# A change to a kernel

A Trainium2 kernel in raw Bass for eight cores. Each change is traced through the code before it is run; then its result is given, and at the end why.

## The inputs

From the reference program:

~~~python
kernel_name = 'mk_sandwich_d1_jaxref_1024_ff3187'
def setup_inputs(seed: int = 0):
    np.random.seed(seed)
    _w = jnp.asarray
    def _L0_attn_setup():
        import jax, jax.numpy as jnp
        import numpy as np
        B, S, H, HS, BLK = (4, 4096, 16, 1024, 64)
        D = HS // H
        key = jax.random.key(seed)
        ks = jax.random.split(key, 7)
        s = np.float32(1.0 / np.sqrt(HS))
        return {'hidden_states': jax.random.normal(ks[0], (B, S, HS), jnp.float32), 'Wq': jax.random.normal(ks[1], (HS, HS), jnp.float32) * s, 'bq': jax.random.normal(ks[2], (HS,), jnp.float32) * s, 'Wk': jax.random.normal(ks[3], (HS, HS), jnp.float32) * s, 'bk': jax.random.normal(ks[4], (HS,), jnp.float32) * s, 'Wv': jax.random.normal(ks[5], (HS, HS), jnp.float32) * s, 'bv': jax.random.normal(ks[6], (HS,), jnp.float32) * s}
    _L0_attn_in = _L0_attn_setup()
    def _L0_ffn_setup():
        import jax, jax.numpy as jnp
        import numpy as np
        DIM = 1024
        HIDDEN = 3072
        SCALE = 1.0 / 127.0
        def _dequant(w_int, dtype):
            return w_int.astype(dtype) * jnp.asarray(SCALE, dtype)
        key = jax.random.key(seed)
        k_x, k_g, k_u, k_d = jax.random.split(key, 4)
        x = jax.random.normal(k_x, (4, 2048, DIM), dtype=jnp.float32)
        w_gate = jax.random.randint(k_g, (HIDDEN, DIM), -127, 128, dtype=jnp.int32)
        w_up = jax.random.randint(k_u, (HIDDEN, DIM), -127, 128, dtype=jnp.int32)
        w_down = jax.random.randint(k_d, (DIM, HIDDEN), -127, 128, dtype=jnp.int32)
        return {'x': x, 'w_gate': w_gate, 'w_up': w_up, 'w_down': w_down}
    _L0_ffn_in = _L0_ffn_setup()
    _d = {
        "L0_attn_hidden_states": _L0_attn_in["hidden_states"],
        "L0_attn_Wq": _L0_attn_in["Wq"],
        "L0_attn_bq": _L0_attn_in["bq"],
        "L0_attn_Wk": _L0_attn_in["Wk"],
        "L0_attn_bk": _L0_attn_in["bk"],
        "L0_attn_Wv": _L0_attn_in["Wv"],
        "L0_attn_bv": _L0_attn_in["bv"],
        "L0_ffn_w_gate": _L0_ffn_in["w_gate"],
        "L0_ffn_w_up": _L0_ffn_in["w_up"],
        "L0_ffn_w_down": _L0_ffn_in["w_down"],
    }
    _x0 = _d["L0_attn_hidden_states"]
    _d["L0_attn_hidden_states"] = jax.random.normal(jax.random.fold_in(jax.random.key(seed), 1), (8, 4096, 1024), dtype=_x0.dtype)
    del _x0
    return _d
~~~

## The kernel

This version passes the check below.

~~~python
import numpy as np
import concourse.bass as bass
import concourse.mybir as mybir
from concourse.bass_utils import run_bass_kernel_spmd
F32 = mybir.dt.float32
BF16 = mybir.dt.bfloat16
I32 = mybir.dt.int32
AF = mybir.ActivationFunctionType
ALU = mybir.AluOpType
S = 4096
DM = 1024
H = 16
FF = 3072
NT = S // 128
NCH = S // 512
NU = 8
NHC = FF // 128
QSCALE = 0.125
DQ = float(np.float32(1.0 / 127.0))
S2 = DQ * DQ
EPS = 1e-5
VW = H * 65
BAND = [(2, 0, 0, 1, 1, 4), (2, 1, 0, 3, 5, 3), (2, 1, 3, -1, 0, 1),
        (3, 0, 0, 2, 3, 4), (3, 1, 0, 4, 7, 1), (3, 1, 1, 0, 0, 3)]
BW = 21 * 64
PW = 2 * (512 + 512 + BW)
WHERE = {(0, -1): 576, (0, 0): 1088, (0, 1): 0, (1, 0): 1216, (1, 1): 128, (1, 2): 640,
         (2, 1): 256, (2, 2): 768, (2, 3): 320, (3, 2): 896, (3, 3): 448, (3, 4): 960}
WQKV, MID, KV, PQ, TOP = 0, 49152, 98304, 147456, 172032
class Eng:
    def __init__(self, e, sem):
        self.e, self.sem, self.n, self.seen = e, sem, 0, {}
    def sig(self, instr):
        instr.then_inc(self.sem, 1)
        self.n += 1
        return self.sem, self.n
    def need(self, *tokens):
        for t in tokens:
            if t is not None and self.seen.get(id(t[0]), 0) < t[1]:
                self.e.wait_ge(t[0], t[1])
                self.seen[id(t[0])] = t[1]
class Dma:
    def __init__(self, nc, name):
        self.sem, self.n = nc.alloc_semaphore(name), 0
    def sig(self, instr):
        instr.then_inc(self.sem, 16)
        self.n += 16
        return self.sem, self.n
def build_nc():
    nc = bass.Bass("TRN2", target_bir_lowering=False)
    def dram_in(name, shape, dtype):
        return nc.dram_tensor(name, shape, dtype, kind="ExternalInput").ap()
    x_in = dram_in("x_in", [S, DM], F32)
    wq_d = dram_in("wq", [NU, 128, 1024], F32)
    wk_d = dram_in("wk", [NU, 128, 1024], F32)
    wv_d = dram_in("wv", [2, 128, 4096], F32)
    bq_d = dram_in("bq", [128, NU], F32)
    bk_d = dram_in("bk", [128, NU], F32)
    bv_d = dram_in("bv", [1, DM], F32)
    wgT_d = dram_in("wgT", [NHC, 128, 1024], I32)
    wuT_d = dram_in("wuT", [NHC, 128, 1024], I32)
    wdT_d = dram_in("wdT", [NHC, 128, 1024], I32)
    out_d = nc.dram_tensor("out", [S, DM], F32, kind="ExternalOutput").ap()
    attn_d = nc.dram_tensor("attn_d", [S, DM], F32, kind="Internal").ap()
    x1_d = nc.dram_tensor("x1_d", [S, DM], F32, kind="Internal").ap()
    wgb_d = nc.dram_tensor("wgb_d", [NHC, 128, 1024], BF16, kind="Internal").ap()
    wub_d = nc.dram_tensor("wub_d", [NHC, 128, 1024], BF16, kind="Internal").ap()
    wdb_d = nc.dram_tensor("wdb_d", [NHC, 128, 1024], BF16, kind="Internal").ap()
    te, dv, ac, po, sy = nc.tensor, nc.vector, nc.scalar, nc.gpsimd, nc.sync
    TE = Eng(te, nc.alloc_semaphore("s_te"))
    DV = Eng(dv, nc.alloc_semaphore("s_dv"))
    AC = Eng(ac, nc.alloc_semaphore("s_ac"))
    PO = Eng(po, nc.alloc_semaphore("s_po"))
    SY = Eng(sy, None)
    base = (nc.sbuf_base + 31) // 32 * 32
    def at(name, off, cols, dtype):
        return nc.alloc_sbuf_tensor_at(name, [128, cols], dtype, offset=base + off)
    wk_sb = at("wk_sb", WQKV, 8192, BF16)
    wv_sb = at("wv_sb", WQKV + 16384, 8192, BF16)
    wq_sb = at("wq_sb", WQKV + 32768, 8192, BF16)
    xTs = [at("xT%d" % i, MID + o, 4096, BF16) for i, o in enumerate((0, 32768, 8192))]
    xst = at("xst", MID + 16384, 3 * DM, F32)
    xn = at("xn", MID + 28672, 2 * DM, BF16)
    bv_rep = at("bv_rep", MID + 40960, DM, F32)
    qg = at("qg", MID + 45056, 1024, BF16)
    kg = at("kg", MID + 47104, 1024, BF16)
    kt = at("kt", KV, 3 * 4096, BF16)
    v_sb = at("v_sb", KV + 24576, 11 * VW, BF16)
    pb = at("pb", PQ, 2 * PW, BF16)
    qb = at("qb", PQ + 4 * PW, 2 * 512, BF16)
    wst = at("wst", TOP, 4 * 1024, F32)
    gacc = at("gacc", TOP + 8192, VW, F32)
    ast = at("ast", TOP + 32768, 3 * 512, F32)
    wg_sb = at("wg_sb", WQKV, NHC * 1024, BF16)
    wu_sb = at("wu_sb", MID, NHC * 1024, BF16)
    wd_sb = at("wd_sb", KV, NHC * 1024, BF16)
    hsw = at("hsw", PQ, NHC * 512, BF16)
    x2T = at("x2T", TOP, 2 * 4096, BF16)
    xx = at("xx", TOP + 16384, 2 * DM, F32)
    attn = at("attn", TOP + 24576, DM, F32)
    xn2 = at("xn2", TOP + 28672, DM, BF16)
    sgb = at("sgb", TOP + 30720, 2 * 512, BF16)
    x1r = at("x1r", TOP + 34816, DM, F32)
    ident = at("ident_sb", TOP + 38912, 128, BF16)
    small = at("small", TOP + 39168, 160, F32)
    bqs, bk = small[:, 0:8], small[:, 8:16]
    mhalf = small[:, 16:17]
    rzs = [small[:, 17 + i * 8:25 + i * 8] for i in range(3)]
    def st_(k):
        return small[:, 49 + k * 12:61 + k * 12]
    def mv_(k):
        return small[:, 109 + k * 2:111 + k * 2]
    def sc_(k, i):
        return small[:, 119 + k * 4 + i:120 + k * 4 + i]
    ps = nc.alloc_psum_tensor("ps", [128, 8 * 512], F32)
    rot, pc, psS = ps[:, 0:1024], ps[:, 1024:2048], ps[:, 2048:4096]
    gp, upp, yp = ps[:, 0:1024], ps[:, 1024:2048], ps[:, 2048:4096]
    tok = {}
    def stats(k, src, scale):
        st, mv = st_(k), mv_(k)
        dv.bn_stats(st[:, 0:6], src[:, 0:512])
        DV.need(DV.sig(dv.bn_stats(st[:, 6:12], src[:, 512:1024])))
        DV.need(DV.sig(dv.bn_aggr(mv, st)))
        t = DV.sig(dv.tensor_scalar(sc_(k, 0), mv[:, 1:2], scale, EPS, ALU.mult, ALU.add))
        PO.need(t, tok["mhalf"])
        return PO.sig(po.tensor_tensor(sc_(k, 1), sc_(k, 0), mhalf, ALU.pow))
    def normalise(k, out, src):
        return DV.sig(dv.tensor_scalar(out, src, mv_(k)[:, 0:1], sc_(k, 1),
                                       ALU.subtract, ALU.mult))
    d_x = [Dma(nc, "d_x%d" % i) for i in range(6)]
    d_xt = [Dma(nc, "d_xt%d" % i) for i in range(4)]
    d_wk = [Dma(nc, "d_wk%d" % i) for i in range(4)]
    d_wq = [Dma(nc, "d_wq%d" % i) for i in range(4)]
    d_wv = [Dma(nc, "d_wv%d" % i) for i in range(2)]
    d_small, d_pc = Dma(nc, "d_small"), Dma(nc, "d_pc")
    d_bv = Dma(nc, "d_bv")
    d_as = [Dma(nc, "d_as%d" % i) for i in range(3)]
    def x_at(t):
        if t in (3, 4, 5):
            return (xx[:, 0:DM], xx[:, DM:2 * DM], attn[:])[t - 3]
        return xst[:, (t % 3) * DM:(t % 3 + 1) * DM]
    def x_load(t):
        SY.need(tok.get(("xn", t - 6 if t < 9 else t - 3)))
        tok["x", t] = d_x[t if t < 6 else t % 3].sig(sy.dma_start(
            x_at(t), x_in[t * 128:(t + 1) * 128, :]))
    for t in range(4):
        x_load(t)
    d_ws = [Dma(nc, "d_ws%d" % i) for i in range(4)]
    for u in range(4):
        tok["wst", u] = d_ws[u].sig(sy.dma_start(wst[:, u * 1024:(u + 1) * 1024], wk_d[u]))
    for t in (4, 5):
        x_load(t)
    tok["mhalf"] = DV.sig(dv.memset(mhalf, -0.5))
    PO.need(PO.sig(po.memset(ident[:], 1.0)))
    tok["id"] = PO.sig(po.affine_select(ident[:], ident[:], [[-1, 128]], ALU.is_equal, 0.0,
                                        base=0, channel_multiplier=1))
    for i in range(2):
        zeros = pb[:, i * PW + 2048:(i + 1) * PW].rearrange("p (h e) -> p h e", h=2)
        po.memset(zeros[:, :, 0:1280].rearrange("p h (g e) -> p h g e", g=4)[:, :, :, 0:64], 0.0)
        po.memset(zeros[:, :, 1280:BW], 0.0)
    tok["ones"] = PO.sig(po.memset(v_sb[:, 64:11 * VW:65], 1.0))
    def w_load(name, d_w, w_sb, w_d, i):
        tok[name, 2 * i] = tok[name, 2 * i + 1] = d_w[i].sig(po.dma_start(
            w_sb[:, i * 2048:(i + 1) * 2048].rearrange("p (u e) -> p u e", u=2),
            w_d[2 * i:2 * i + 2].rearrange("u p e -> p u e")))
    def wk_cast(u):
        AC.need(tok["wst", u])
        tok["wk", u] = AC.sig(ac.activation(wk_sb[:, u * 1024:(u + 1) * 1024],
                                            wst[:, u * 1024:(u + 1) * 1024], AF.Identity))
    def wk_load(i):
        w_load("wk", d_wk, wk_sb, wk_d, i)
    def wq_load(i):
        w_load("wq", d_wq, wq_sb, wq_d, i)
    def wv_load(n):
        tok["wv", n] = d_wv[n].sig(po.dma_start(wv_sb[:, n * 4096:(n + 1) * 4096], wv_d[n]))
    d_small.sig(ac.dma_start(bqs, bq_d))
    t_small = d_small.sig(ac.dma_start(bk, bk_d))
    tok["bv"] = d_bv.sig(ac.dma_start(bv_rep[:], bv_d.to_broadcast([128, DM])))
    AC.need(tok["mhalf"])
    ac.activation(sc_(0, 3), mhalf, AF.Exp)
    def ln1_a(t):
        DV.need(tok["x", t], tok.get(("xn", t - 2)))
        tok["r0", t] = stats(3 + t % 2, x_at(t), 1.0)
    def ln1_b(t):
        DV.need(tok["r0", t], tok.get(("xTr", t - 2)))
        tok["xn", t] = normalise(3 + t % 2, xn[:, (t % 2) * DM:(t % 2 + 1) * DM], x_at(t))
        if t < 3:
            x_load(t + 6)
        elif 6 <= t < NT - 3:
            x_load(t + 3)
    def xT_tile(t):
        return xTs[t // 4 % 3].rearrange("p (d k) -> p d k", d=8)[
            :, :, t % 4 * 128:(t % 4 + 1) * 128]
    def xT_dma(t):
        SY.need(tok["xn", t], tok.get(("qmm", t // 4 - 3)))
        tok["xT", t] = tok["xTr", t] = d_xt[t % 4].sig(sy.dma_start_transpose(
            xT_tile(t), xn[:, (t % 2) * DM:(t % 2 + 1) * DM]))
    def xT_pe(t):
        bank = psS[:, (t % 4) * 512:(t % 4 + 1) * 512].bitcast(BF16)
        TE.need(tok["xn", t], tok["id"], tok.get(("xT", t - 4)))
        for d in range(8):
            mm = te.transpose(bank[:, d * 128:(d + 1) * 128],
                              xn[:, (t % 2) * DM + d * 128:(t % 2) * DM + (d + 1) * 128], ident[:])
        tok["xTr", t] = t_t = TE.sig(mm)
        AC.need(t_t)
        tok["xT", t] = AC.sig(ac.activation(
            xT_tile(t), bank.rearrange("p (d k) -> p d k", d=8), AF.Identity))
    rot_free, rot_n = [None, None], [0]
    def rot_bank():
        b = rot_n[0] % 2
        rot_n[0] += 1
        TE.need(rot_free[b])
        return b, rot[:, b * 512:(b + 1) * 512]
    def v_slot(t):
        return 10 if t == 0 else (t - 1) % 10
    def xT_sl(c, dc, lo, w):
        return xTs[c % 3][:, dc * 512 + lo:dc * 512 + lo + w]
    def q_buf(c, u):
        o = (c * NU + u) % 2 * 512
        return qb[:, o:o + 512]
    def qk_group(c, u, name, w_sb, between=None):
        b, bank = rot_bank()
        TE.need(tok[name, u], *(tok["xT", 4 * c + j] for j in range(4)))
        for dc in range(8):
            if dc == 4 and between is not None:
                between()
            mm = te.matmul(bank, w_sb[:, u * 1024 + dc * 128:u * 1024 + (dc + 1) * 128],
                           xT_sl(c, dc, 0, 512), start=(dc == 0), stop=(dc == 7))
        return b, bank, TE.sig(mm)
    def k_group(c, u):
        b, bank, t = qk_group(c, u, "wk", wk_sb)
        AC.need(t, t_small)
        o = (c % 3) * 4096 + u * 512
        if c == 0:
            ac.activation(kg[:, u * 128:(u + 1) * 128], bank[:, 0:128], AF.Identity,
                          bias=bk[:, u:u + 1], scale=1.0)
        rot_free[b] = tok["k", c, u] = AC.sig(ac.activation(
            kt[:, o:o + 512], bank, AF.Identity, bias=bk[:, u:u + 1], scale=1.0))
    def q_group(c, u, between=None):
        b, bank, t = qk_group(c, u, "wq", wq_sb, between)
        tok["qmm", c] = t
        DV.need(t, tok["bqs"])
        if c == 0:
            dv.tensor_scalar(qg[:, u * 128:(u + 1) * 128], bank[:, 0:128],
                             QSCALE, bqs[:, u:u + 1], ALU.mult, ALU.add)
        rot_free[b] = tok["q", c, u] = DV.sig(dv.tensor_scalar(
            q_buf(c, u), bank, QSCALE, bqs[:, u:u + 1],
            ALU.mult, ALU.add))
    def v_group(c, j, n):
        t = 4 * c + j
        b, bank = rot_bank()
        TE.need(tok["wv", n], tok["xT", t])
        for dc in range(8):
            mm = te.matmul(bank, xT_sl(c, dc, j * 128, 128),
                           wv_sb[:, n * 4096 + dc * 512:n * 4096 + (dc + 1) * 512],
                           start=(dc == 0), stop=(dc == 7))
        t_v = TE.sig(mm)
        tok["vmm", c] = t_v
        DV.need(t_v, tok["bv"], tok["ones"])
        o = v_slot(t) * VW + n * 520
        rot_free[b] = tok["v", t, n] = DV.sig(dv.tensor_tensor(
            v_sb[:, o:o + 520].rearrange("p (h e) -> p h e", e=65)[:, :, 0:64],
            bank.rearrange("p (h e) -> p h e", e=64),
            bv_rep[:, n * 512:(n + 1) * 512].rearrange("p (h e) -> p h e", e=64), ALU.add))
    def k_tile(k, u, h):
        if k == 0:
            return kg[h * 64:h * 64 + 64, u * 128:u * 128 + 128]
        o = (k // 4 % 3) * 4096 + u * 512 + (k % 4) * 128
        return kt[h * 64:h * 64 + 64, o:o + 128]
    def v_tile(t, u, h):
        o = v_slot(t) * VW + (2 * u + h) * 65
        return v_sb[:, o:o + 65]
    def p_unit(c, u, i):
        o = (c * NU + u) % 2 * PW + i * 1024
        return pb[:, o:o + 1024].rearrange("p (h e) -> p h e", h=2)
    def p_band(c, u):
        o = (c * NU + u) % 2 * PW + 2048
        return pb[:, o:o + 2 * BW].rearrange("p (h e) -> p h e", h=2)
    def p_groups(c, u, i):
        o = (i - 2) * 640 + 64
        return p_band(c, u)[:, :, o:o + 640].rearrange("p h (g e) -> p h g e", g=2)[:, :, :, 0:256]
    s_free = [None, None]
    def scores(c, u, i, buf):
        TE.need(s_free[buf], tok["k", c, u], tok["q", c, u], tok["q", 0, u])
        if i == 3 and c + 1 < NCH:
            TE.need(tok["k", c + 1, u])
        sp = psS[:, buf * 1024:(buf + 1) * 1024]
        q = q_buf(c, u)
        if i == 0:
            pieces = [(j * 128, 4 * c + j, qg[:, u * 128:(u + 1) * 128], 128) for j in range(4)]
        elif i == 1:
            pieces = [(0, 0, q, 512)]
        else:
            pieces = [(g * 256 + b * 64, 4 * c + k, q[:, qf * 64:(qf + n) * 64], n * 64)
                      for unit, g, b, k, qf, n in BAND if unit == i and 0 < 4 * c + k < NT]
        for col, k, qs, w in pieces:
            for h in (0, 1):
                mm = te.matmul(sp[:, h * 512 + col:h * 512 + col + w], k_tile(k, u, h),
                               qs[h * 64:h * 64 + 64, :], start=True, stop=True)
        tok["s", c, u] = t_s = TE.sig(mm)
        AC.need(t_s)
        if i < 2:
            s_free[buf] = tok["p", c, u, i] = AC.sig(ac.activation(
                p_unit(c, u, i), sp.rearrange("p (h e) -> p h e", h=2), AF.Exp))
            return
        pg, sg = p_groups(c, u, i), sp.rearrange("p (h g e) -> p h g e", h=2, g=2)
        lo = min(p[0] for p in pieces if p[0] >= 256) - 256
        hi = max(p[0] + p[3] for p in pieces) - 256
        for a, b in ((0, lo), (hi, 256)):
            if a < b:
                ac.activation(pg[:, :, 0, a:b], sg[:, :, 0, a:b], AF.Exp)
        s_free[buf] = tok["p", c, u, i] = AC.sig(ac.activation(
            pg[:, :, :, lo:hi], sg[:, :, :, lo:hi], AF.Exp))
        for row, col in ((64, 0), (0, 192)):
            PO.need(tok["p", c, u, i], (PO.sem, PO.n))
            tok["m", c, u] = PO.sig(po.memset(pg[row:row + 64, :, :, col:col + 64], 0.0))
            PO.need(tok["m", c, u])
    as_n = [0]
    def to_attn(n, heads, src, dst):
        par = as_n[0] % 3
        as_n[0] += 1
        w = n * heads
        rz = rzs[par][:, 0:w].rearrange("p (h t) -> p h t", h=heads)
        DV.need(tok.get(("as", par)), tok.get(("ns", par)))
        DV.need(DV.sig(dv.reciprocal(rz, src[:, :, :, 64])))
        a = ast[:, par * 512:par * 512 + w * 64]
        tok["ns", par] = t_n = DV.sig(dv.tensor_tensor(
            a.rearrange("p (t h e) -> p h t e", h=heads, e=64), src[:, :, :, 0:64],
            rz.rearrange("p h (t o) -> p h t o", o=1).to_broadcast([128, heads, n, 64]), ALU.mult))
        SY.need(t_n)
        tok["as", par] = d_as[par].sig(sy.dma_start(
            dst, a.rearrange("p (t e) -> p t e", t=n)))
        return t_n
    def pv(c, u):
        TE.need(tok.get("ctx"), tok["p", c, u, 1], tok["m", c, u])
        TE.need(*(tok["v", t, u // 4] for t in range(max(4 * c - 1, 0), min(4 * c + 5, NT))),
                tok["v", 0, u // 4])
        j0 = 1 if c == 0 else 0
        for h in (0, 1):
            for j in range(j0, 4):
                o = pc[:, h * 512 + j * 65:h * 512 + (j + 1) * 65]
                keys = [k for k in (j - 1, j, j + 1) if 0 < 4 * c + k < NT]
                te.matmul(o, p_unit(c, u, 1)[:, h, j * 128:(j + 1) * 128], v_tile(0, u, h),
                          start=True, stop=False)
                for k in keys:
                    w = WHERE[j, k]
                    mm = te.matmul(o, p_band(c, u)[:, h, w:w + 128], v_tile(4 * c + k, u, h),
                                   start=False, stop=(k == keys[-1]))
            for j in range(4):
                mm = te.matmul(pc[:, h * 512 + 260:h * 512 + 325],
                               p_unit(c, u, 0)[:, h, j * 128:(j + 1) * 128],
                               v_tile(4 * c + j, u, h), start=(j == 0), stop=(j == 3))
        DV.need(TE.sig(mm))
        src = pc.rearrange("p (h x) -> p h x", h=2)[:, :, j0 * 65:260].rearrange(
            "p h (t e) -> p h t e", e=65)
        to_attn(4 - j0, 2, src, attn_d.rearrange("(t p) e -> p t e", p=128)[
            :, 4 * c + j0:4 * c + 4, u * 128:(u + 1) * 128])
        tok["attn", c] = tuple(tok.get(("as", i)) for i in range(3))
        part = pc.rearrange("p (h x) -> p h x", h=2)[:, :, 260:325]
        g = gacc[:, u * 130:(u + 1) * 130].rearrange("p (h e) -> p h e", h=2)
        if c == 0:
            ins = dv.tensor_copy(g, part)
        else:
            DV.need(tok["g", c - 1, u])
            ins = dv.tensor_tensor(g, part, g, ALU.add)
        tok["ctx"] = tok["g", c, u] = DV.sig(ins)
    order = [1, 2, 3, 4, 5, 6, 7, 0]
    tiles = [4 * c + j for c in order for j in range(4)]
    d_at, d_xt2 = Dma(nc, "d_at"), [Dma(nc, "d_xt2%d" % i) for i in range(4)]
    d_xx = [Dma(nc, "d_xx%d" % i) for i in range(2)]
    d_xs = [Dma(nc, "d_xs%d" % i) for i in range(2)]
    def ln_load(i):
        t = tiles[i]
        SY.need(*tok["attn", t // 4])
        SY.need(tok.get(("x1", i - 1)), tok.get(("xfree", i - 2)), tok.get(("x1st", i - 2)))
        tok["at", i] = d_at.sig(sy.dma_start(attn[:], attn_d[t * 128:(t + 1) * 128, :]))
        tok["xx", i] = d_xx[i % 2].sig(sy.dma_start(
            xx[:, (i % 2) * DM:(i % 2 + 1) * DM], x_in[t * 128:(t + 1) * 128, :]))
    def ln_b(i):
        DV.need(tok["at", i])
        tok["r1", i] = stats(0, attn, 1.0)
    def ln_c(i):
        t = tiles[i]
        xs = xx[:, (i % 2) * DM:(i % 2 + 1) * DM]
        DV.need(tok["r1", i], tok["xx", i])
        DV.need(normalise(0, attn[:], attn[:]))
        tok["x1", i] = DV.sig(dv.tensor_add(xs, xs, attn[:]))
        PO.need(tok["x1", i])
        tok["x1st", i] = d_xs[i % 2].sig(po.dma_start(x1_d[t * 128:(t + 1) * 128, :], xs))
    def ln_d(i):
        DV.need(tok["x1", i])
        tok["r2", i] = stats(1, xx[:, (i % 2) * DM:(i % 2 + 1) * DM], 1.0)
    def ln_e(i):
        n, j = i // 4, i % 4
        DV.need(tok["r2", i], tok.get(("x2T", i - 1)))
        tok["xfree", i] = normalise(1, xn2[:], xx[:, (i % 2) * DM:(i % 2 + 1) * DM])
        SY.need(tok["xfree", i], tok.get(("gu", n - 2)))
        if n == 1:
            SY.need(tok["gdone"])
        tok["x2T", i] = d_xt2[j].sig(sy.dma_start_transpose(
            x2T[:, (n % 2) * 4096:(n % 2 + 1) * 4096].rearrange(
                "p (d k) -> p d k", d=8)[:, :, j * 128:(j + 1) * 128], xn2[:]))
    ln_steps = (ln_b, ln_c, ln_d, ln_e)
    casts = [(w[i], wb[i]) for w, wb in ((wgT_d, wgb_d), (wuT_d, wub_d), (wdT_d, wdb_d))
             for i in range(NHC)]
    d_wf = [Dma(nc, "d_wf%d" % i) for i in range(NHC // 2)]
    d_wd = [Dma(nc, "d_wd%d" % i) for i in range(NHC // 2)]
    def ffn_load(i, w_sb, w_d, d):
        return d[i].sig(po.dma_start(
            w_sb[:, i * 2048:(i + 1) * 2048].rearrange("p (u e) -> p u e", u=2),
            w_d[2 * i:2 * i + 2].rearrange("u p e -> p u e")))
    def gate_up_load(i):
        ffn_load(i, wg_sb, wgb_d, d_wf)
        tok["wf", i] = ffn_load(i, wu_sb, wub_d, d_wf)
    w_turn = {2: ((wk_load, 2),), 3: ((wk_load, 3),), 4: ((wv_load, 0),), 5: ((wv_load, 1),),
              6: ((wq_load, 0), (wq_load, 1)), 7: ((wq_load, 2), (wq_load, 3))}
    for t in range(9):
        for load, i in w_turn.get(t, ()):
            load(i)
        if t == 1:
            ln1_b(0)
        if t < 8:
            ln1_a(t)
        if t >= 2:
            ln1_b(t - 1)
        if t < 4:
            wk_cast(t)
        if t >= 1:
            xT_pe(t - 1)
        if t >= 4:
            k_group(0, t - 4)
    DV.need(t_small)
    tok["bqs"] = DV.sig(dv.tensor_scalar(bqs, bqs, QSCALE, None, ALU.mult))
    for u in range(5):
        k_group(1, u)
    for c in (0, 1):
        for u in range(5, NU):
            k_group(c, u)
    for n in range(2):
        for j in range(4):
            v_group(0, j, n)
    q_group(0, 0)
    slots = [(c, u) for c in range(NCH) for u in range(NU)]
    v_order = [(0, 0), (1, 0), (2, 0), (0, 1), (1, 1), (2, 1), (3, 0), (3, 1)]
    for n, (c, u) in enumerate(slots):
        more = c + 1 < NCH
        scores(c, u, 0, 0)
        scores(c, u, 1, 1)
        if more and c > 0:
            k_group(c + 1, u)
        few = c in (0, NCH - 1) and n + 1 < len(slots)
        if few:
            q_group(*slots[n + 1], lambda: scores(c, u, 2, 0))
            scores(c, u, 3, 1)
        elif n + 1 < len(slots):
            q_group(*slots[n + 1])
        if n >= 1:
            pv(*slots[n - 1])
        if not few:
            scores(c, u, 2, 0)
            scores(c, u, 3, 1)
        if more:
            v_group(c + 1, *v_order[u])
        if c + 2 < NCH:
            t = 4 * (c + 2)
            for f, j in (((ln1_a, 0),), ((ln1_b, 0), (xT_dma, 0), (ln1_a, 1)),
                         ((ln1_b, 1), (xT_dma, 1)), ((ln1_a, 2),),
                         ((ln1_b, 2), (xT_dma, 2), (ln1_a, 3)),
                         ((ln1_b, 3), (xT_dma, 3)), (), ())[u]:
                f(t + j)
        if 3 <= c < 7 and u == 0 or n == 61:
            ln_load(c - 3)
        if 3 <= c < 7 and 2 <= u < 6:
            ln_steps[u - 2](c - 3)
        for w, wb in casts[max(n - 8, 0) * 3 // 2:max(n - 7, 0) * 3 // 2]:
            tok["cast"] = d_pc.sig(po.dma_start(wb, w))
        if not more:
            PO.need(tok["cast"], tok["k", 7, 7], tok["vmm", 7], tok["qmm", 6], tok["xT", NT - 1])
            gate_up_load(u)
    d_xr, d_out, d_end = Dma(nc, "d_xr"), Dma(nc, "d_out"), Dma(nc, "d_end")
    def y_load(i):
        t = tiles[i]
        SY.need(tok.get(("out", i - 1)), tok["x1st", i])
        return d_xr.sig(sy.dma_start(x1r[:], x1_d[t * 128:(t + 1) * 128, :]))
    def y_scale():
        DV.need(DV.sig(dv.tensor_scalar(sc_(2, 2), sc_(2, 1), S2, None, ALU.mult)))
        return DV.sig(dv.scalar_tensor_tensor(sc_(2, 3), mv_(2)[:, 0:1], -1.0, sc_(2, 2),
                                              ALU.mult, ALU.mult))
    def y_tail(i):
        t = tiles[i]
        ys = yp[:, (i % 2) * 1024:(i % 2 + 1) * 1024]
        t_x1 = y_load(i)
        DV.need(tok["y", i])
        DV.need(stats(2, ys, S2 * S2))
        AC.need(y_scale())
        t_n = AC.sig(ac.activation(ys, ys, AF.Identity, bias=sc_(2, 3), scale=sc_(2, 2)))
        DV.need(t_n, t_x1)
        tok["yf", i] = DV.sig(dv.tensor_add(x1r[:], x1r[:], ys))
        PO.need(tok["yf", i])
        tok["out", i] = d_out.sig(po.dma_start(out_d[t * 128:(t + 1) * 128, :], x1r[:]))
    def y_last(i):
        t = tiles[i]
        ys = yp[:, (i % 2) * 1024:(i % 2 + 1) * 1024]
        t_x1 = y_load(i)
        st, mv = st_(2), mv_(2)
        for half in (0, 1):
            cols = slice(half * 512, (half + 1) * 512)
            for hc in range(NHC):
                mm = te.matmul(ys[:, cols], hsw[:, hc * 512 + 384:(hc + 1) * 512],
                               wd_sb[:, hc * DM + half * 512:hc * DM + (half + 1) * 512],
                               start=(hc == 0), stop=(hc == NHC - 1))
            DV.need(TE.sig(mm))
            t_st = DV.sig(dv.bn_stats(st[:, half * 6:half * 6 + 6], ys[:, cols]))
        DV.need(t_st)
        DV.need(DV.sig(dv.bn_aggr(mv, st)))
        PO.need(DV.sig(dv.tensor_scalar(sc_(2, 0), mv[:, 1:2], S2 * S2, EPS, ALU.mult, ALU.add)))
        DV.need(PO.sig(po.tensor_tensor(sc_(2, 1), sc_(2, 0), mhalf, ALU.pow)))
        t_s = y_scale()
        AC.need(t_s)
        t_n = AC.sig(ac.activation(ys[:, 512:1024], ys[:, 512:1024], AF.Identity,
                                   bias=sc_(2, 3), scale=sc_(2, 2)))
        DV.need(t_s)
        DV.need(DV.sig(dv.tensor_scalar(ys[:, 0:512], ys[:, 0:512], mv[:, 0:1], sc_(2, 2),
                                        ALU.subtract, ALU.mult)), t_x1)
        for half in (0, 1):
            cols = slice(half * 512, (half + 1) * 512)
            SY.need(DV.sig(dv.tensor_add(x1r[:, cols], x1r[:, cols], ys[:, cols])))
            tok["out", i] = d_end.sig(sy.dma_start(out_d[t * 128:(t + 1) * 128, cols],
                                                   x1r[:, cols]))
            DV.need(t_n)
    def gate(g):
        n, hc = g // NHC, g % NHC
        xTn = x2T[:, (n % 2) * 4096:(n % 2 + 1) * 4096]
        p2 = slice((g % 2) * 512, (g % 2 + 1) * 512)
        if g < 2:
            TE.need(rot_free[g])
        TE.need(*(tok["x2T", 4 * n + j] for j in range(4)))
        TE.need(tok.get(("sg", g - 2)), tok["wf", hc // 2])
        for dc in range(8):
            mm = te.matmul(gp[:, p2], wg_sb[:, hc * 1024 + dc * 128:hc * 1024 + (dc + 1) * 128],
                           xTn[:, dc * 512:(dc + 1) * 512], start=(dc == 0), stop=(dc == 7))
        tok["gate", g] = TE.sig(mm)
    def silu(g):
        p2 = slice((g % 2) * 512, (g % 2 + 1) * 512)
        AC.need(tok["gate", g], tok.get(("hu", g - 2)))
        tok["sg", g] = AC.sig(ac.activation(sgb[:, p2], gp[:, p2], AF.Silu, scale=DQ))
    def up(g):
        n, hc = g // NHC, g % NHC
        xTn = x2T[:, (n % 2) * 4096:(n % 2 + 1) * 4096]
        p2 = slice((g % 2) * 512, (g % 2 + 1) * 512)
        TE.need(tok.get(("hu", g - 2)), tok["ctx"])
        for dc in range(8):
            mm = te.matmul(upp[:, p2], wu_sb[:, hc * 1024 + dc * 128:hc * 1024 + (dc + 1) * 128],
                           xTn[:, dc * 512:(dc + 1) * 512], start=(dc == 0), stop=(dc == 7))
        tok["gu", n] = t_u = TE.sig(mm)
        if g >= 2:
            silu(g)
        DV.need(tok["sg", g], t_u)
        tok["hu", g] = DV.sig(dv.tensor_tensor(hsw[:, hc * 512:(hc + 1) * 512],
                                               upp[:, p2], sgb[:, p2], ALU.mult))
    gate(0)
    silu(0)
    gate(1)
    silu(1)
    pv(7, 7)
    gate(2)
    up(0)
    up(1)
    PO.need(tok["s", 7, 7], tok["gu", 0])
    def tile0_out():
        for i in range(2):
            tok["gdone"] = to_attn(1, 8, gacc[:, i * 520:(i + 1) * 520].rearrange(
                "p (h t e) -> p h t e", t=1, e=65), attn_d[0:128, i * 512:(i + 1) * 512].rearrange(
                "p (t e) -> p t e", t=1))
        tok["attn", 0] = tuple(tok["as", i] for i in range(3))
        SY.need(*tok["attn", 0])
    for n in range(NCH):
        for hc in range(NHC):
            g = NHC * n + hc
            if g >= 3:
                gate(g)
            if g >= 2:
                up(g)
            if g == 3:
                tile0_out()
            i, step = 4 * (n + 1) + hc // 6, hc % 6
            if n + 1 < NCH and 1 <= step < 5:
                ln_steps[step - 1](i)
                if step == 3 and i + 1 < NT:
                    ln_load(i + 1)
            if n == 0 and 2 <= hc < 6:
                gate_up_load(hc + 6)
            elif n == 0 and 6 <= hc < 18:
                tok["wd", hc - 6] = ffn_load(hc - 6, wd_sb, wdb_d, d_wd)
        for tt in range(4):
            i = 4 * n + tt
            ys = yp[:, (i % 2) * 1024:(i % 2 + 1) * 1024]
            TE.need(tok.get(("yf", i - 2)), *s_free)
            if i == NT - 1:
                y_last(i)
                break
            for hc in range(NHC):
                if tt == 0:
                    TE.need(tok["hu", NHC * n + hc], tok["wd", hc // 2])
                for half in (0, 1):
                    mm = te.matmul(ys[:, half * 512:(half + 1) * 512],
                                   hsw[:, hc * 512 + tt * 128:hc * 512 + (tt + 1) * 128],
                                   wd_sb[:, hc * DM + half * 512:hc * DM + (half + 1) * 512],
                                   start=(hc == 0), stop=(hc == NHC - 1))
            tok["y", i] = TE.sig(mm)
            y_tail(i)
    SY.need(tok["out", NT - 2], tok["out", NT - 1])
    return nc
def kernel(L0_attn_hidden_states, L0_attn_Wq, L0_attn_bq, L0_attn_Wk, L0_attn_bk,
           L0_attn_Wv, L0_attn_bv, L0_ffn_w_gate, L0_ffn_w_up, L0_ffn_w_down):
    def rows(w, n):
        w = np.asarray(w).reshape(n, 128, -1, 128)
        return np.ascontiguousarray(w.transpose(0, 3, 2, 1)).reshape(n, 128, -1)
    x = np.roll(np.asarray(L0_attn_hidden_states), 64, axis=1)
    shared = {
        "wq": rows(L0_attn_Wq, 8), "wk": rows(L0_attn_Wk, 8),
        "wv": np.ascontiguousarray(np.asarray(L0_attn_Wv).reshape(2, 512, 8, 128).transpose(
            0, 3, 2, 1)).reshape(2, 128, 4096),
        "bq": np.ascontiguousarray(np.asarray(L0_attn_bq).reshape(8, 128).T),
        "bk": np.ascontiguousarray(np.asarray(L0_attn_bk).reshape(8, 128).T),
        "bv": np.ascontiguousarray(np.asarray(L0_attn_bv)).reshape(1, DM),
        "wgT": rows(L0_ffn_w_gate, 24), "wuT": rows(L0_ffn_w_up, 24),
        "wdT": np.ascontiguousarray(np.asarray(L0_ffn_w_down).T).reshape(24, 128, 1024),
    }
    nc = build_nc()
    in_maps = [{"x_in": np.ascontiguousarray(x[b]), **shared} for b in range(8)]
    res = run_bass_kernel_spmd(nc, in_maps, core_ids=list(range(8)))
    return np.stack([np.roll(res.results[b]["out"], -64, axis=0) for b in range(8)], axis=0)
~~~

## The check

Each version is built for the chip and then run in the instruction-level simulator with its race detector on. The run must end, and the outputs must be finite and agree with the reference within bounds. A version can fail by a data race, a semaphore race, a deadlock, NaN or inf, wrong values, a read of memory that it has not written, or a refusal by the build. The simulator fills memory that was never written with NaN and refuses most reads of bytes that still belong to an earlier tile. The race detector takes semaphore waits and drains, with what follows from them, as order. Queue order serves between TensorE's matmuls and transposes, except in the row-tile case below; on another engine it does not order a compute instruction's write after an earlier compute instruction's read, whatever the distance. It also counts as data races, when nothing orders them, two engines on one PSUM bank and 32-partition quadrant, reads included; two matmuls from different row tiles of one tiling mode into one bank and quadrant; and two Pool instructions in which different Q7 cores both read or both write the same 16 partitions, the cores being counted from each operand's start partition. A wait on an engine's compute instruction covers its earlier compute instructions. Most reads of SBUF or PSUM bytes last written under another tensor's name are refused, padding included.

## Change 1, to the kernel above

~~~diff
--- before.py
+++ after.py
@@ -129,7 +129,6 @@
                                        ALU.subtract, ALU.mult))
     d_x = [Dma(nc, "d_x%d" % i) for i in range(6)]
     d_xt = [Dma(nc, "d_xt%d" % i) for i in range(4)]
-    d_wk = [Dma(nc, "d_wk%d" % i) for i in range(4)]
     d_wq = [Dma(nc, "d_wq%d" % i) for i in range(4)]
     d_wv = [Dma(nc, "d_wv%d" % i) for i in range(2)]
     d_small, d_pc = Dma(nc, "d_small"), Dma(nc, "d_pc")
@@ -143,11 +142,15 @@
         SY.need(tok.get(("xn", t - 6 if t < 9 else t - 3)))
         tok["x", t] = d_x[t if t < 6 else t % 3].sig(sy.dma_start(
             x_at(t), x_in[t * 128:(t + 1) * 128, :]))
+    d_ws = [Dma(nc, "d_ws%d" % i) for i in range(4)]
+    def wst_at(u):
+        return wst[:, u % 4 * 1024:(u % 4 + 1) * 1024]
+    def wst_load(u):
+        SY.need(tok.get(("wk", u - 4)))
+        tok["wst", u] = d_ws[u % 4].sig(sy.dma_start(wst_at(u), wk_d[u]))
     for t in range(4):
         x_load(t)
-    d_ws = [Dma(nc, "d_ws%d" % i) for i in range(4)]
-    for u in range(4):
-        tok["wst", u] = d_ws[u].sig(sy.dma_start(wst[:, u * 1024:(u + 1) * 1024], wk_d[u]))
+    wst_load(0)
     for t in (4, 5):
         x_load(t)
     tok["mhalf"] = DV.sig(dv.memset(mhalf, -0.5))
@@ -164,18 +167,19 @@
             w_sb[:, i * 2048:(i + 1) * 2048].rearrange("p (u e) -> p u e", u=2),
             w_d[2 * i:2 * i + 2].rearrange("u p e -> p u e")))
     def wk_cast(u):
-        AC.need(tok["wst", u])
-        tok["wk", u] = AC.sig(ac.activation(wk_sb[:, u * 1024:(u + 1) * 1024],
-                                            wst[:, u * 1024:(u + 1) * 1024], AF.Identity))
-    def wk_load(i):
-        w_load("wk", d_wk, wk_sb, wk_d, i)
+        out = wk_sb[:, u * 1024:(u + 1) * 1024]
+        if u < 2:
+            AC.need(tok["wst", u])
+            tok["wk", u] = AC.sig(ac.activation(out, wst_at(u), AF.Identity))
+        else:
+            DV.need(tok["wst", u])
+            tok["wk", u] = DV.sig(dv.tensor_copy(out, wst_at(u)))
     def wq_load(i):
         w_load("wq", d_wq, wq_sb, wq_d, i)
     def wv_load(n):
         tok["wv", n] = d_wv[n].sig(po.dma_start(wv_sb[:, n * 4096:(n + 1) * 4096], wv_d[n]))
     d_small.sig(ac.dma_start(bqs, bq_d))
     t_small = d_small.sig(ac.dma_start(bk, bk_d))
-    tok["bv"] = d_bv.sig(ac.dma_start(bv_rep[:], bv_d.to_broadcast([128, DM])))
     AC.need(tok["mhalf"])
     ac.activation(sc_(0, 3), mhalf, AF.Exp)
     def ln1_a(t):
@@ -184,9 +188,7 @@
     def ln1_b(t):
         DV.need(tok["r0", t], tok.get(("xTr", t - 2)))
         tok["xn", t] = normalise(3 + t % 2, xn[:, (t % 2) * DM:(t % 2 + 1) * DM], x_at(t))
-        if t < 3:
-            x_load(t + 6)
-        elif 6 <= t < NT - 3:
+        if 6 <= t < NT - 3:
             x_load(t + 3)
     def xT_tile(t):
         return xTs[t // 4 % 3].rearrange("p (d k) -> p d k", d=8)[
@@ -412,29 +414,50 @@
     def gate_up_load(i):
         ffn_load(i, wg_sb, wgb_d, d_wf)
         tok["wf", i] = ffn_load(i, wu_sb, wub_d, d_wf)
-    w_turn = {2: ((wk_load, 2),), 3: ((wk_load, 3),), 4: ((wv_load, 0),), 5: ((wv_load, 1),),
-              6: ((wq_load, 0), (wq_load, 1)), 7: ((wq_load, 2), (wq_load, 3))}
-    for t in range(9):
-        for load, i in w_turn.get(t, ()):
-            load(i)
-        if t == 1:
-            ln1_b(0)
-        if t < 8:
-            ln1_a(t)
-        if t >= 2:
+    def ln_pair(t):
+        ln1_a(t)
+        if t % 4:
             ln1_b(t - 1)
-        if t < 4:
-            wk_cast(t)
-        if t >= 1:
-            xT_pe(t - 1)
-        if t >= 4:
-            k_group(0, t - 4)
+    for t in range(4):
+        ln_pair(t)
+    ln1_b(3)
+    x_load(6)
+    x_load(7)
+    for t in (0, 1):
+        xT_pe(t)
+    wk_cast(0)
+    for t in (2, 3):
+        xT_pe(t)
+    k_group(0, 0)
+    for u in range(1, 5):
+        wst_load(u)
+    for t in range(4, 8):
+        ln_pair(t)
+    ln1_b(7)
+    for t in (4, 5, 6):
+        xT_pe(t)
+    wk_cast(1)
+    k_group(0, 1)
+    xT_pe(7)
+    wst_load(5)
+    for u in (2, 3):
+        wk_cast(u)
+        wst_load(u + 4)
+    tok["bv"] = d_bv.sig(sy.dma_start(bv_rep[:], bv_d.to_broadcast([128, DM])))
+    x_load(8)
+    for u in range(4, NU):
+        wk_cast(u)
+    PO.need(tok["wst", 6])
+    for n in range(2):
+        wv_load(n)
+    for i in range(4):
+        wq_load(i)
     DV.need(t_small)
     tok["bqs"] = DV.sig(dv.tensor_scalar(bqs, bqs, QSCALE, None, ALU.mult))
-    for u in range(5):
+    for u in (0, 1):
         k_group(1, u)
-    for c in (0, 1):
-        for u in range(5, NU):
+    for u in range(2, NU):
+        for c in (0, 1):
             k_group(c, u)
     for n in range(2):
         for j in range(4):
@@ -449,11 +472,14 @@
         if more and c > 0:
             k_group(c + 1, u)
         few = c in (0, NCH - 1) and n + 1 < len(slots)
-        if few:
+        if few and c:
             q_group(*slots[n + 1], lambda: scores(c, u, 2, 0))
             scores(c, u, 3, 1)
         elif n + 1 < len(slots):
             q_group(*slots[n + 1])
+            if few:
+                scores(c, u, 2, 0)
+                scores(c, u, 3, 1)
         if n >= 1:
             pv(*slots[n - 1])
         if not few:
~~~

### Trace

1. The diff, hunk by hunk.
- `d_wk` (four DMA semaphores) is removed.
- `wst_at` and `wst_load` are new: four 4 KiB staging slots in `wst`, semaphores `d_ws[u % 4]`, and a reload wait on `("wk", u - 4)`. Only `wst_load(0)` is issued early.
- `wk_cast` uses ScalarE for u < 2 and VectorE otherwise. `wk_load` goes, and the `bv` load leaves the ScalarE queue.
- `ln1_b` no longer calls `x_load(t + 6)` for t < 3.
- The prologue loop is replaced by `ln_pair` blocks, grouped `xT_pe` calls, casts and loads. It touches `xn`, `xst`, `xTs`, `wst`, `wk_sb`, `rot` and `psS`.
- The K groups are reordered: (1,0), (1,1), then u = 2 to 7 for both chunks.
- In the slot loop, c = 0 runs `q_group` before scores 2 and 3 instead of inserting scores 2 into it.

2. Staging slots.
Trips: `wst_load(0)` needs nothing. Loads 1, 2 and 3 need nothing and go to slots 1 to 3. `wst_load(4)` reuses slot 0, and `wk_cast(0)` is already emitted, so `SY.need(tok.get(("wk", u - 4)))` holds a real ScalarE token. `wst_load(5)` follows `wk_cast(1)`; loads 6 and 7 follow casts 2 and 3 in their loop.
Each `d_ws` goes 16, then 32. The second DMA is issued only after a cast that itself waited for 16, so no increment can be confused with another. Both DMAs move fp32 to fp32, legal on the SP queue; `tensor_copy` from fp32 to bf16 between SBUF tensors is ordinary VectorE work.

3. Does `gacc` (TOP+8192, 4160 bytes) collide with slots 2 and 3 of `wst`?
The last readers are casts 6 and 7 on VectorE, and the first `gacc` write is the VectorE copy in `pv(0, 0)`. Queue order does not order that write after the reads. However, `k_group(0, 6)` and `k_group(0, 7)` make TensorE wait on `tok["wk", 6]` and `tok["wk", 7]`, and `pv` has `DV.need(TE.sig(mm))` for a later matmul. The copy is therefore after both casts.

4. Input tiles.
`x_load(6)` and `x_load(7)` follow `ln1_b(3)`, so xn tokens 0 and 1 exist; `x_load(8)` waits on xn 2. `ln1_b(6)` and `ln1_b(7)` issue loads 9 and 10 to slots 0 and 1 before load 8 goes to slot 2. The slots and semaphores are distinct, and each load waits on the normalise that last read its slot. `ln1_a(8)` comes in the slot loop, after `x_load(8)`, so its token exists.

5. Is there a cycle through the SP queue?
SP order: x 0–3, wst 0, x 4, 5, 6, 7, wst 1–4, x 9, 10, wst 5, 6, 7, bv, x 8. The wait for `wk` 0 needs ScalarE after transposes 0 and 1, which need only early tiles. The xn 6 and 7 waits need loads already issued. The casts behind wst 5 to 7 read slots loaded earlier. `PO.need(tok["wst", 6])` stands after every Pool statistic of the prologue. No cycle appears.

6. Normalised tiles: `xn` is `2 * DM` wide, hence two slots, t % 2.
The writer is `normalise(3 + t % 2, xn[:, (t % 2) * DM:...], x_at(t))`; the reader is `te.transpose(..., xn[:, (t % 2) * DM + d * 128: ...], ident[:])`. The guard on reuse is `DV.need(tok["r0", t], tok.get(("xTr", t - 2)))`, and `tok.get` gives whatever token exists when the Python line runs.

7. Running the first block by hand.
- `ln_pair(0)`: `ln1_a(0)`.
- `ln_pair(1)`: `ln1_a(1)`, `ln1_b(0)` writes slot 0.
- `ln_pair(2)`: `ln1_a(2)`, `ln1_b(1)` writes slot 1.
- `ln_pair(3)`: `ln1_a(3)`, `ln1_b(2)` writes slot 0 again.
- `ln1_b(3)` writes slot 1 again.
Only then come `xT_pe(0)` and `xT_pe(1)`. At `ln1_b(2)` the key `("xTr", 0)` is absent, so `need` receives None and emits no wait. The same holds for `("xTr", 1)` at `ln1_b(3)`. In the old loop, trip t = 1 ran `xT_pe(0)` before trip t = 3 ran `ln1_b(2)`, so the token was there.

8. Does another wait order the overwrite after the transpose?
VectorE before `ln1_b(2)` waits only on x DMA tokens, its own semaphore and Pool's `r0` tokens. Pool waits on VectorE's tokens. None depends on TensorE. In the other direction, `xT_pe(0)` waits on `tok["xn", 0]`, a value reached before `ln1_b(2)` runs, and on `id`; neither holds VectorE back. The engines synchronise only through semaphores, as the Trainium skill's architecture page states. TensorE's read of slot 0 for tile 0 and VectorE's write of slot 0 for tile 2 are therefore unordered. If VectorE arrives first, tile 0's columns get tile 2's data.

9. The second block.
`ln1_b(4)` and `ln1_b(5)` find `xTr` 2 and 3 set. `ln1_b(6)` and `ln1_b(7)` are emitted before `xT_pe(4)` and `xT_pe(5)`, so their guards are None too and the hazard repeats. The statistics slots (3 + t % 2) remain guarded: `ln1_a(t)` asks for `("xn", t - 2)`, present for t = 2 to 7.

10. PSUM in the prologue.
`xT_pe(4..7)` wait on `("xT", t - 4)`, which ScalarE signals after reading the bank. `rot` banks alternate, with `rot_free` set by each K evacuation. `scores(0, 0, ...)` reuses `psS` after TensorE has waited for all eight xT tokens in the K groups. Nothing new collides.

11. Slot loop at c = 0.
The next `q_group` writes the other half of `qb`. VectorE's wait on that group's matmul covers the earlier scores that read the half. Scores 2 and 3 then read the current half, as in the middle chunks, and their P tokens are set before the following `pv`. This closes.

12. Weighing.
The staging, load and cast rearrangements hold. The missing `xTr` waits before `ln1_b(2)`, `ln1_b(3)`, `ln1_b(6)` and `ln1_b(7)` leave write-after-read pairs on `xn` between VectorE and TensorE with no order at all. The race detector should report them however the timing falls; wrong values would occur only on some schedules. The forecast is a data race on `xn`, met first at tile 2's normalise against tile 0's transpose.

Verdict before the run: it fails with a data race (chance of passing: 3 in 100).

### Result

The version failed with a data race.

~~~text
RaceCondition: Single-core race (core 0)
WRITE(xn_50) without proper synchronization with prior op READ(xn_50) which is PE instruction #1, but this WRITE is only synchronized with PE instructions through #0.
Prior Instruction I-145 :  PE Matmult out=[dt.bfloat16@ps_set+4096:[[8192, 128], [1, 128]]] in=[dt.bfloat16@ident_sb_71_set:[[128, 128], [1, 128]], dt.bfloat16@xn_50_set:[[2048, 128], [1, 128]]] start_tensor_calc=True stop_tensor_calc=True is_transpose=True tile_size=(128, 128) tile_position=(0, 0) 
Current Instruction I-136 : DVE TensorScalarPtr out=[dt.bfloat16@xn_50_set:[[2048, 128], [1, 1024]]] in=[dt.float32@xst_49_set+2048:[[3072, 128], [1, 1024]], dt.float32@small_72_set+115:[[160, 128], [1, 1]], dt.float32@small_72_set+132:[[160, 128], [1, 1]]] op0=AluOpType.subtract reverse0=False op1=AluOpType.mult reverse1=False apply_transpose=False is_tensor_scalar_addr=False is_scalar_tensor_tensor=False is_tensor_tensor_scan=False negate_second_output=False  update:S[s_dv]++1
~~~

## Trying a fix

Steps 7 and 8 found this fault. The WRITE, I-136 on VectorE, is `ln1_b(2)` refilling slot 0 of `xn_50` from `xst_49_set+2048`; the READ, I-145 (PE instruction #1), belongs to `xT_pe(0)`. Step 9's tiles 6 and 7 need the same repair.

~~~diff
--- before.py
+++ after.py
@@ -419,4 +419,5 @@
         if t % 4:
             ln1_b(t - 1)
+            xT_pe(t - 1)
     for t in range(4):
         ln_pair(t)
@@ -424,9 +425,6 @@
     x_load(6)
     x_load(7)
-    for t in (0, 1):
-        xT_pe(t)
     wk_cast(0)
-    for t in (2, 3):
-        xT_pe(t)
+    xT_pe(3)
     k_group(0, 0)
     for u in range(1, 5):
@@ -435,6 +433,4 @@
         ln_pair(t)
     ln1_b(7)
-    for t in (4, 5, 6):
-        xT_pe(t)
     wk_cast(1)
     k_group(0, 1)
~~~

Each `xT_pe(t - 2)` now precedes `ln1_b(t)`, so all eight prologue tiles from 2 on get a real `xTr` token where one is due. The new risk is a cycle: `ln1_b(6)` waits for `xT_pe(4)`, which stands behind `k_group(0, 0)`. That group needs only early tiles and `wk_cast(0)`, fed by the early `wst_load(0)`, so none closes. The staging and `gacc` overlap remain ordered. A pass is likely. Chance of passing: 90 in 100.

The patched version passed the check.

The pass confirms that the `xTr` waits return for tiles 2, 3, 6 and 7; no hunk was run alone, and the patched version was not run on a chip. The patch cures the fault: in the prologue VectorE now runs ahead of the transposes by no more than the two slots of `xn`; `wk_cast(0)` now follows transpose 2. The forecast's "all eight prologue tiles from 2 on" is wrong: tiles 2 to 7 are six.

## Why change 1 failed

The deciding rule is in the code: a `tok.get` lookup makes a wait only if the producer was emitted earlier in the Python program. In the kernel before the change, `xT_pe(t - 1)` stood in every trip from t = 1 and set the token in time for the same guard.

A chip is exposed too: by the Trainium skill's architecture page, engines synchronise only through semaphores, so VectorE may overwrite tile 0 before TensorE reads it.

The trace in hindsight. Step 7 decided it: run by hand, the block shows the token missing when the guard is evaluated. Step 8 then excludes any indirect order, and step 12 forecast the pair that was reported.

Step 9's second occurrence, at tiles 6 and 7, is not in the message. The patched version mends it as well, since `ln_pair` now emits `xT_pe(4)` and `xT_pe(5)` before the guards that need them.

The patched version keeps the staging, the reordered K groups and the changed slot loop, so the check raises nothing against steps 2 to 4, 10 and 11. Step 5's finding of no cycle also holds there, although `wk` 0 now comes after transposes 0 to 2 on ScalarE.

To carry over. When a change regroups emitted calls whose waits come from `tok.get(...)`, list for each guarded write whether the reader's token is already set when that line runs; an absent key silently drops the wait, which is safe only where the buffer has no earlier use left to wait for.
